# A change to a kernel

A Trainium2 kernel in raw Bass. Each change is traced through the code before it is run; then its result is given, and at the end why.

## The inputs

The reference program's inputs, by name, type and shape:

~~~text
x: float32 [16, 56, 128]
ctx_1024: float32 [16, 1500, 128]
fside_SxS2_0: float32 [56, 1500]
L0_attn_Wq: float32 [128, 128]
L0_attn_Wk: float32 [128, 128]
L0_attn_Wv: float32 [128, 128]
L0_attn_Wo: float32 [128, 128]
L0_xattn_W_q: float32 [128, 1024]
L0_xattn_W_k: float32 [128, 1024]
L0_xattn_W_v: float32 [128, 1024]
L0_xattn_W_out: float32 [1024, 128]
L0_xattn_b_out: float32 [128]
L0_ffn_gate_w: float32 [128, 8]
L0_ffn_w1: float32 [8, 128, 512]
L0_ffn_w2: float32 [8, 512, 128]
L1_attn_wq_c: float32 [128]
L1_attn_wq_b: float32 [128]
L1_attn_wk_c: float32 [128]
L1_attn_wk_b: float32 [128]
L1_attn_wv_c: float32 [128]
L1_attn_wv_b: float32 [128]
L1_attn_wo_c: float32 [128]
L1_attn_wo_b: float32 [128]
L1_xattn_W_q: float32 [128, 128]
L1_xattn_b_q: float32 [128]
L1_xattn_W_k: float32 [128, 128]
L1_xattn_b_k: float32 [128]
L1_xattn_W_v: float32 [128, 128]
L1_xattn_b_v: float32 [128]
L1_xattn_W_o: float32 [128, 128]
L1_xattn_b_o: float32 [128]
L1_ffn_Wg: float32 [128, 8]
L1_ffn_bg: float32 [8]
L1_ffn_Wt: float32 [128, 1]
L1_ffn_bt: float32 [1]
L1_ffn_W1: float32 [8, 128, 512]
L1_ffn_b1: float32 [8, 512]
L1_ffn_W2: float32 [8, 512, 128]
L1_ffn_b2: float32 [8, 128]
~~~

## The kernel

This version passes the check below. Parts that the changes do not touch are left out, as marked.

~~~python
import math
import numpy as np
import concourse.bass as bass
from concourse import mybir
from contextlib import ExitStack
B, S, D = 16, 56, 128
NTOK = B * S
HALF = NTOK // 2
HB = B // 2
NH = 16
HQ = NH * S
NT = HQ // 128
HD = D // NH
XD = 64
S2 = 1500
KC = 125
NC = S2 // KC
KB = 500
NKB = S2 // KB
E = 8
FF = 512
NF = FF // 128
CAP = 2 * S // E
EPS = 1e-5
THRESHOLD = 0.125
TROWS = (128, 2 * S)
GROUPS = ((4, 3), (4, 4))
GA = 4
QUAD = 4 * HD
WCOLS = E + 1
HL_COLS = 4 * S2 + 4 * HQ + 2 * NC * 128 + 6 * 512 + S2 + HQ
CONST_LOADS = 6
SA_LOADS, XA_LOADS, FFN_LOADS = 12, 9, 6 + B
def decoder_kernel(nc, t, out):
    fp32, fp32r = mybir.dt.float32, mybir.dt.float32r
    ALU, ACT, AX = mybir.AluOpType, mybir.ActivationFunctionType, mybir.AxisListType.X
    ctx = ExitStack()
    with ctx:
        def sb(name, shape, dt=fp32):
            return ctx.enter_context(nc.sbuf_tensor(name, shape, dt))
        def sem(name):
            return ctx.enter_context(nc.semaphore(name))
        ident = sb("ident", [128, 128])
        ones = sb("ones", [128, 128])
# ... lines 45 to 48 left out
        expert_mask = sb("expert_mask", [128, E])
# ... lines 50 to 61 left out
        b1 = sb("b1", [128, 2, E * NF])
        b2 = sb("b2", [128, D])
        X = sb("X", [128, NTOK])
        QO = sb("QO", [128, B, HQ])
# ... lines 66 to 76 left out
        HL = sb("HL", [128, HL_COLS], fp32r)
        hl_taken = [0]
        def halved(rows, cols):
            at = hl_taken[0]
            hl_taken[0] += cols
            assert hl_taken[0] <= HL_COLS, hl_taken
            return HL[0:rows, at:at + cols]
# ... lines 84 to 86 left out
        bias_rows = halved(128, S2)
        bias_sel = halved(128, HQ)
        w1 = [ctxT[:, i * FF:(i + 1) * FF] for i in range(2)]
        w2 = [ctxV[:, i * NF:(i + 1) * NF, :] for i in range(2)]
        k_now = vo_fold[:, :, :].rearrange("p h c -> p (h c)")[:, 4 * 128:4 * 128 + S2]
        hl_taken = [0]
        kH_flat, kL_flat = halved(128, S2), halved(128, S2)
        k_quad = [[halved(3 * QUAD, S2) for j in range(4)] for i in range(2)]
        q_quad_diag = [halved(3 * QUAD, HQ) for i in range(2)]
        def tile_prob(l, g, j):
            if l == 1 and g == 1 and j == 3:
                return ctxV[:, :, :].rearrange("p c d -> p (c d)")[0:TROWS[l], 0:S2]
            return prob[g][0:TROWS[l], j, :]
        hidden = prob[0][:, :, 0:NTOK]
        QO_flat = QO[:, :, :].rearrange("p b q -> p (b q)")
        taken = [0]
        def carve(rows, cols):
            at = taken[0]
            taken[0] += cols
            assert taken[0] <= B * HQ
            return QO_flat[0:rows, at:at + cols]
# ... lines 108 to 119 left out
        v_flat = carve(S, B * D)
        v_all = v_flat.rearrange("p (b d) -> p b d", b=B)
        v_now = [carve(S, D) for i in range(2)]
        sm_d = [carve(128, NT * S).rearrange("p (j s) -> p j s", j=NT) for i in range(2)]
        sm_p = [carve(128, NT * S + 128 - S) for i in range(2)]
        sm_pT = [carve(S, HQ) for i in range(2)]
        sm_stat = carve(128, 2 * 4 * NT).rearrange("p (i k j) -> p i k j", i=2, k=4)
        taken = [0]
        w_blk = carve(128, NTOK).rearrange("p (b s) -> p b s", b=B)
        w_blk_e = carve(128, 2 * NTOK).rearrange("p (a s) -> p a s", a=2)
        w_cols = carve(128, 2 * NTOK).rearrange("p (a s) -> p a s", a=2)
        gate = carve(S, B * WCOLS).rearrange("p (b e) -> p b e", b=B)
        gate2 = carve(S, B * E).rearrange("p (b e) -> p b e", b=B)
        routed = carve(S, B * E).rearrange("p (b e) -> p b e", b=B)
        gate_stat = carve(S, 4 * B).rearrange("p (k b) -> p k b", k=4)
        gT = carve(128, S)
        work, work2 = carve(128, 64), carve(128, 64)
        top8 = carve(128, 16).rearrange("p (r t) -> p r t", r=2)
        w_be = carve(128, S)
        prob0, prob1 = (prob[g][:, :, :].rearrange("p j n -> p (j n)") for g in range(2))
        XC, SQ, XN = (prob1[:, i * NTOK:(i + 1) * NTOK] for i in range(3))
# ... lines 141 to 143 left out
        PS = ctx.enter_context(nc.psum_tensor("PS", [128, 8, 512], fp32))
        PSF = PS[:, :, :].rearrange("p a b -> p (a b)")
        def two(bank):
            return PS[:, bank:bank + 2, 0:HALF]
        def halves(x):
            return x.rearrange("p (a b) -> p a b", a=2)
        ld_x, ld_const, ld_sa, ld_fold, ld_xa, ld_ffn, ld_bias = (
# ... lines 151 to 153 left out
        x_ready = sem("x_ready")
        ln_mean, ln_centred, ln_squared, ln_var, ln_std, xn_ready = (
            sem(n) for n in ("ln_mean", "ln_centred", "ln_squared", "ln_var", "ln_std", "xn_ready"))
        dve_step = sem("dve_step")
        pool_step = sem("pool_step")
        pool_count = [0]
        names = ("q k v qkv diag wo scores sub exp norm tr vnow trc pv att out").split()
        sa = [{n: sem(f"sa{l}_{n}") for n in names} for l in range(2)]
        fold_mm, fold_ev = sem("fold_mm"), sem("fold_ev")
        bias_split = sem("bias_split")
        names = ("q diag scores mx exp tr trc pv idiag inv invc norm out "
                 "qh trh tra stack kspl vspl kmm kev vmm vev vo wo qp qpa qpd").split()
        xa = [{n: sem(f"xa{l}_{n}") for n in names} for l in range(2)]
        ld_k = [sem(f"ld_k{l}") for l in range(2)]
        ld_v = sem("ld_v")
        names = ("logit gexp gsub gates gtr blk wsel wmm wcols h hact y ymul b2mm").split()
        ff = [{n: sem(f"ff{l}_{n}") for n in names} for l in range(2)]
        ld_w = [[sem(f"ld_w{l}{i}") for i in range(2)] for l in range(2)]
        class Chain:
            def __init__(self):
                self.count = 0
            def link(self, eng, ins):
                ins.then_inc(dve_step, 1)
                self.count = self.count + 1
                eng.wait_ge(dve_step, self.count)
        def norm_tensor(pe, n):
# ... lines 180 to 183 left out
            else:
                pe.wait_ge(x_ready, n)
            for h in range(2):
                mm = nc.tensor.matmul(PS[:, h, 0:HALF], mean_w[:, :], X[:, h * HALF:(h + 1) * HALF],
# ... lines 188 to 194 left out
        def norm_scalar(act, n):
            act.wait_ge(ln_centred, n + 1)
            nc.scalar.activation(SQ[:, :], XC[:, :], ACT.Square).then_inc(ln_squared, 1)
            act.wait_ge(ln_var, n + 1)
            nc.scalar.activation(halves(SQ[:, :]), two(2), ACT.Sqrt, bias=eps[:, 0:1]).then_inc(ln_std, 1)
        def norm_vector(dve, n, chain):
            dve.wait_ge(ln_mean, n + 1)
            nc.vector.tensor_tensor(halves(XC[:, :]), halves(X[:, :]), two(0), ALU.subtract)\
                .then_inc(ln_centred, 1)
            dve.wait_ge(ln_std, n + 1)
            chain.link(dve, nc.vector.reciprocal(SQ[:, :], SQ[:, :]))
            nc.vector.tensor_tensor(XN[:, :], XC[:, :], SQ[:, :], ALU.mult).then_inc(xn_ready, 1)
        def wait_past(eng, signal, b, back):
            if not isinstance(b, int) or b >= back:
                eng.wait_ge(signal, b - (back - 1))
        def live(b):
            return not isinstance(b, int) or 0 <= b < B
        def rounds(eng, step):
            for i in range(4):
                step(i, i % 2)
            with eng.Fori(4, B - 3, 2) as i:
                step(i, 0)
                step(i + 1, 1)
            for i in range(B - 2, B + 2):
                step(i, i % 2)
        def self_tensor(pe, l, n):
            m = sa[l]
            if l == 0:
                pe.wait_ge(ld_sa, 16 * SA_LOADS)
            pe.wait_ge(xn_ready, n + 1)
            for w in range(2):
                for h in range(2):
# ... lines 227 to 234 left out
            def scores(b, p):
                wait_past(pe, m["sub"], b, 2)
                pe.wait_ge(m["diag"], b + 1)
                for j in range(NT):
                    mm = nc.tensor.matmul(PS[:, p, j * S:(j + 1) * S], q_diag[p][:, j * 128:(j + 1) * 128],
                                          k_all[:, bass.ds(b * S, S)], start=True, stop=True)
                mm.then_inc(m["scores"], 1)
            def turn(b, p):
                pe.wait_ge(m["norm"], b + 1)
                base = (2 + 2 * p) * 512
                for j in range(NT):
                    mm = nc.tensor.transpose(PSF[:, base + j * 128:base + (j + 1) * 128],
                                             sm_p[p][:, j * S:j * S + 128], ident[:, :])
                mm.then_inc(m["tr"], 1)
            def await_values(b):
                pe.wait_ge(m["vnow"], b + 1)
                pe.wait_ge(m["trc"], b + 1)
                wait_past(pe, m["att"], b, 2)
            def values(b, p):
                for j in range(4):
                    r = slice(32 * j, 32 * j + 32)
                    mm = nc.tensor.matmul(PS[r, 6 + p, 0:4 * S], v_now[p][:, r],
                                          sm_pT[p][:, j * 4 * S:(j + 1) * 4 * S], start=True, stop=True)
                mm.then_inc(m["pv"], 1)
            scores(0, 0)
            scores(1, 1)
            def step(i, p):
                if live(i + 2):
                    scores(i + 2, p)
                if live(i - 2):
                    await_values(i - 2)
                if live(i - 1):
                    turn(i - 1, 1 - p)
                if live(i - 2):
                    values(i - 2, p)
# ... lines 270 to 276 left out
            mm.then_inc(m["out"], 1)
        def self_gpsimd(pool, l):
            m = sa[l]
            def diagonal(b, p):
                wait_past(pool, m["scores"], b, 2)
                q = q_all[:, bass.ds(b * S, S)].rearrange("p (a q) -> p a q", a=1)
                nc.gpsimd.tensor_tensor(
                    q_diag[p][:, :].rearrange("p (h q) -> p h q", h=NH), q.broadcast_to([128, NH, S]),
                    head_mask[:, :].rearrange("p (h a) -> p h a", a=1).broadcast_to([128, NH, S]),
                    ALU.mult).then_inc(m["diag"], 1)
            pool.wait_ge(m["qkv"], 1)
            diagonal(0, 0)
            diagonal(1, 1)
            pool.wait_ge(ld_sa, 16 * SA_LOADS)
            pool.wait_ge(m["qkv"], 3)
            nc.gpsimd.tensor_tensor(
                wo_quad,
                sa_w[l][:, 3, :].rearrange("p (a o) -> p a o", a=1).broadcast_to([128, 4, 128]),
                quad_mask[:, :].rearrange("p (h a) -> p h a", a=1).broadcast_to([128, 4, 128]),
                ALU.mult).then_inc(m["wo"], 1)
            with pool.Fori(2, B - 1, 2) as i:
                for k in range(2):
                    diagonal(i + k, k)
        def self_scalar(act, l):
            m = sa[l]
            def exps(b, p):
                act.wait_ge(m["sub"], b + 1)
                wait_past(act, m["norm"], b, 2)
                nc.scalar.activation(sm_d[p][:, :, :], sm_d[p][:, :, :], ACT.Exp).then_inc(m["exp"], 1)
            def copy_probs(b, p):
                act.wait_ge(m["tr"], b + 1)
                wait_past(act, m["pv"], b, 2)
                base = (2 + 2 * p) * 512
                nc.scalar.activation(sm_pT[p][:, 0:HQ], PSF[0:S, base:base + HQ], ACT.Copy).then_inc(m["trc"], 1)
            def take_values(b, p):
                wait_past(act, m["pv"], b, 2)
                nc.scalar.activation(v_now[p][:, :], v_flat[:, bass.ds(b * D, D)], ACT.Copy).then_inc(m["vnow"], 1)
            def copy_out(b, p):
                act.wait_ge(m["pv"], b + 1)
                nc.scalar.activation(att[:, bass.ds(b * 4 * S, 4 * S)], PS[:, 6 + p, 0:4 * S], ACT.Copy)\
                    .then_inc(m["att"], 1)
            act.wait_ge(m["qkv"], 3)
            exps(0, 0)
            def step(i, p):
                if live(i + 1):
                    exps(i + 1, 1 - p)
                if live(i - 2):
                    copy_out(i - 2, p)
                if live(i - 1):
                    take_values(i - 1, 1 - p)
                    copy_probs(i - 1, 1 - p)
# ... lines 328 to 359 left out
            def stat(p, k):
                return sm_stat[:, p, k, :]
            def spread(x):
                return x.rearrange("p (j a) -> p j a", a=1).broadcast_to([128, NT, S])
            def centre(b, p):
                dve.wait_ge(m["scores"], b + 1)
                sc = PS[:, p, 0:NT * S].rearrange("p (j k) -> p j k", j=NT)
                chain.link(dve, nc.vector.tensor_reduce(stat(p, 0), sc, AX, ALU.max))
                wait_past(dve, m["norm"], b, 2)
                nc.vector.tensor_tensor(sm_d[p][:, :, :], sc, spread(stat(p, 0)), ALU.subtract)\
                    .then_inc(m["sub"], 1)
            def normalise(b, p):
                dve.wait_ge(m["exp"], b + 1)
                chain.link(dve, nc.vector.tensor_reduce(stat(p, 1), sm_d[p][:, :, :], AX, ALU.add))
                chain.link(dve, nc.vector.reciprocal(stat(p, 2), stat(p, 1)))
                wait_past(dve, m["tr"], b, 2)
                nc.vector.tensor_tensor(sm_p[p][:, 0:NT * S].rearrange("p (j s) -> p j s", j=NT), sm_d[p][:, :, :], spread(stat(p, 2)), ALU.mult)\
                    .then_inc(m["norm"], 1)
            centre(0, 0)
            start = chain.count
            def step(i, p):
                if live(i):
                    chain.count = i * 3 + start
                if live(i + 1):
                    centre(i + 1, 1 - p)
                if live(i):
                    normalise(i, p)
# ... lines 387 to 393 left out
        def fold_tensor(pe):
            pe.wait_ge(ld_fold, 16 * 4)
            for k in range(8):
                odd, r = k // 2 % 2, slice(XD * (k // 2 % 2), XD * (k // 2 % 2) + XD)
                for j in range(4):
                    pair = 4 * (k % 2) + j
                    mm = nc.tensor.matmul(PS[:, k, j * 128:(j + 1) * 128], fold_in[r, 2 * (k // 4), pair, :],
                                          fold_in[r, 2 * (k // 4) + 1, pair, :], start=True, stop=True)
                mm.then_inc(fold_mm, 1)
        def fold_scalar(act):
            for k in range(8):
                act.wait_ge(fold_mm, k + 1)
                dst = (qk_fold, vo_fold)[k // 4][:, :, :].rearrange("p (g a) c -> p a g c", a=2)
                nc.scalar.activation(dst[:, k // 2 % 2, 4 * (k % 2):4 * (k % 2) + 4, :],
                                     PS[:, k, :].rearrange("p (h c) -> p h c", h=4), ACT.Copy,
                                     scale=XD ** -0.5 if k < 4 else 1.0).then_inc(fold_ev, 1)
        def bias_vector(dve, chain):
            f, s = prob0[:, 0:S2], prob0[:, S2:S2 + HQ]
            dve.wait_ge(ld_bias, 48)
            nc.vector.tensor_copy(bias_sel, s)
            chain.link(dve, nc.vector.tensor_copy(bias_rows, f))
            nc.vector.tensor_tensor(bias_rows[64:128, :], f[64:128, :], bias_rows[64:128, :].bitcast(fp32),
                                    ALU.subtract).then_inc(bias_split, 1)
        def by_scalar(g, k):
            return k % 3 == 0 or g == 0 and k % 3 == 2
        def slot_chunks(l, s):
            if s < GA:
                return 1, range(3 * s, 3 * s + 3)
            n = NC // GROUPS[l][1]
            return 0, range(n * (s - GA), n * (s - GA) + n)
        def copied(m, b, g, k):
            mine = [(h, c) for h in range(2) for c in range(NC) if by_scalar(h, c) == by_scalar(g, k)]
            return m["tra" if by_scalar(g, k) else "trc"], len(mine) * b + mine.index((g, k)) + 1
# ... lines 427 to 555 left out
            def products(b, par, g, k, first):
                if k >= 2:
                    product(b, par, g, k - 2)
                elif not first:
                    pb, pp, pg = (b, par, 0) if g else (b - 1, 1 - par, 1)
                    product(pb, pp, pg, NC - 2 + k)
                    if k == 1:
                        sums(pb, pg)
# ... lines 564 to 639 left out
            def once(x):
                o = ones[0:x.shape[0], 0:1]
                if len(x.shape) == 3:
                    o = o.rearrange("p (a b) -> p a b", a=1)
                return o.broadcast_to(list(x.shape))
            def link(ins):
                ins.then_inc(pool_step, 1)
                pool_count[0] = pool_count[0] + 1
                steps[0] += 1
                pool.wait_ge(pool_step, pool_count[0])
            def halve(hi, lo, x, last):
                link(nc.gpsimd.tensor_tensor(hi, x, once(x), ALU.mult))
                nc.gpsimd.tensor_tensor(lo, x, hi.bitcast(fp32), ALU.subtract).then_inc(last, 1)
# ... lines 653 to 690 left out
            def context(b):
                pool.wait_ge(ld_v, (b + 1) * 16)
                for i in range(3):
                    wait_past(pool, m["pv"], 2 * NC * b + 4 * i, 9)
                    c = slice(4 * i, 4 * i + 4)
                    halve(vH[0:KC, c, :], vL[0:KC, c, :], ctxV[0:KC, c, :], m["vspl"])
            def batch(b, par):
                if not (isinstance(b, int) and b == B - 1):
                    queries(b + 1, 1 - par)
                    keys(b + 1, 1 - par)
                if l == 0:
                    context(b)
# ... lines 703 to 719 left out
            def load(b):
                if l == 0:
                    wait_past(sp, m["kspl"], b, 1)
                else:
                    wait_past(sp, m["vmm"], 3 * b, 1)
                sp.dma_start(ctxT[:, :], t["ctx_T"][bass.ds(b, 1), :, :].rearrange("a p n -> (a p) n"))\
                    .then_inc(ld_k[l], 16)
                if l == 0:
                    wait_past(sp, m["vspl"], 3 * b, 1)
                    sp.dma_start(ctxV[0:KC, :, :],
                                 t["ctx_1024"][bass.ds(b, 1), :, :].rearrange("a (c p) d -> (a p) c d", p=KC))\
                        .then_inc(ld_v, 16)
# ... lines 732 to 747 left out
            def keys(b, piece):
                act.wait_ge(m["kmm"], NKB * b + piece + 1)
                if piece == 0:
                    wait_past(act, m["kspl"], NKB * b, 1)
                nc.scalar.activation(k_now[:, piece * KB:(piece + 1) * KB], PS[:, 7, 0:KB], ACT.Identity,
                                     bias=xa_bias[:, 1:2]).then_inc(m["kev"], 1)
# ... lines 754 to 780 left out
            def copy_inv(b, g):
                n = 128 * GROUPS[l][g] if l == 0 else TROWS[l]
                act.wait_ge(m["inv"], 2 * b + g + 1)
                wait_past(act, m["norm"], 2 * b + g, 1)
                nc.scalar.activation(inv_cols[:, 0:n], PS[:, 7, 0:n], ACT.Copy).then_inc(m["invc"], 1)
            def chunk(b, g, k, first):
                if l == 1 and k == 0 and not first:
                    copy_inv(*((b, 0) if g else (b - 1, 1)))
                copy_chunk(b, g, k)
                if l == 0 and k == 1 and not first:
                    copy_inv(*((b, 0) if g else (b - 1, 1)))
# ... lines 792 to 827 left out
        def cross_vector(dve, l, chain):
# ... lines 829 to 838 left out
            else:
                nc.vector.tensor_copy(wq_quad, xa_w[:, 0, :].rearrange("p (j a c) -> p j a c", j=4, a=1)
                                      .broadcast_to([128, 4, 3, QUAD])).then_inc(m["vo"], 1)
                for j in range(4):
                    dve.wait_ge(m["qp"], j + 1)
# ... lines 844 to 846 left out
            def values(b, par, piece):
                dve.wait_ge(m["vmm"], 3 * b + piece + 1)
                if piece == 0:
                    wait_past(dve, m["pv"], 2 * NC * b, 2 * NC + 1)
                nc.vector.tensor_tensor(
                    vals[par][0:KC, 4 * piece:4 * piece + 4, :],
                    PS[0:KC, 7, :].rearrange("p (c d) -> p c d", c=4),
                    xa_bv[0:KC, :].rearrange("p (a d) -> p a d", a=1).broadcast_to([KC, 4, D]),
                    ALU.add).then_inc(m["vev"], 1)
            def maxima(b, s):
                r = slice(0, TROWS[l])
                for j in range(NKB):
                    dve.wait_ge(m["scores"], NKB * (tiles * b + s) + j + 1)
                    ins = nc.vector.tensor_reduce(part_max[r, s % 2, j:j + 1], PS[r, j, 0:KB], AX, ALU.max)
                    if j < NKB - 1:
                        ins.then_inc(dve_step, 1)
                        chain.count = chain.count + 1
                chain.link(dve, ins)
                wait_past(dve, m["exp"], NKB * (tiles * b + s) + NKB - 1, NKB * tiles)
                nc.vector.tensor_reduce(neg_max[r, s:s + 1], part_max[r, s % 2, :], AX, ALU.max, negate=True)\
                    .then_inc(m["mx"], 1)
            def copy_chunk(b, g, k):
                at = 2 * NC * b + NC * g + k
                n = TROWS[l] * GROUPS[l][g]
                if l == 0:
                    dve.wait_ge(m["trh"], at + 1)
                    wait_past(dve, m["pv"], at, 3)
                    nc.vector.tensor_tensor(pL[k % 3][0:KC, 0:n], PS[0:KC, 3 + k % 2, 0:n],
                                            pH[k % 3][0:KC, 0:n].bitcast(fp32), ALU.subtract)\
                        .then_inc(m["trc"], 1)
                elif not by_scalar(g, k):
                    dve.wait_ge(m["tr"], at + 1)
                    wait_past(dve, m["pv"], at, 3)
                    nc.vector.tensor_copy(pT[k % 3][0:KC, 0:n], PS[0:KC, 3 + k % 2, 0:n]).then_inc(m["trc"], 1)
            def reciprocals(b, g):
# ... lines 882 to 887 left out
                nc.vector.tensor_tensor(
# ... lines 889 to 891 left out
                    row_inv[r, c].rearrange("p (j a) -> p j a", a=1).broadcast_to([n, size, n]),
                    ALU.mult).then_inc(m["idiag"], 1)
            def scale_out(b, g):
                dve.wait_ge(m["invc"], 2 * b + g + 1)
                dve.wait_ge(m["pv"], 2 * NC * b + NC * g + NC)
                n = 128 * GROUPS[l][g] if l == 0 else TROWS[l]
                dst = QO_flat[:, bass.ds(b * HQ + g * GA * 128, n)] if l == 0 else \
                    out_q[:, bass.ds(b * 4 * S + g * n, n)]
                nc.vector.tensor_tensor(dst, PS[:, 5 + g, 0:n], inv_cols[:, 0:n], ALU.mult).then_inc(m["norm"], 1)
            def chunk(b, g, k, first):
                copy_chunk(b, g, k)
                if k == 2 and not first:
                    scale_out(*((b, 0) if g else (b - 1, 1)))
                if k == NC - 1:
                    reciprocals(b, g)
            def queries(b, par, part):
                dve.wait_ge(m["qh"], b + 1)
                n = HQ // 2
                c = slice(part * n, part * n + n)
                nc.vector.tensor_tensor(qL[par][:, c], QO_flat[:, bass.ds(b * HQ + part * n, n)],
                                        qH[par][:, c].bitcast(fp32), ALU.subtract).then_inc(m["q"], 1)
            def batch(b, par):
                first = isinstance(b, int) and b == 0
# ... lines 915 to 949 left out
            nc.vector.scalar_tensor_tensor(halves(X[:, :]), two(0), bias, halves(X[:, :]), ALU.add, ALU.add)\
                .then_inc(x_ready, 1)
        def experts_tensor(pe, l, n):
            m = ff[l]
            ng = E if l == 0 else WCOLS
            pe.wait_ge(xn_ready, n + 1)
            if l == 0:
                pe.wait_ge(ld_ffn, 16 * FFN_LOADS)
            for b in range(B):
                mm = nc.tensor.matmul(PS[0:S, 6, b * ng:(b + 1) * ng], XN[:, b * S:(b + 1) * S],
                                      gate_w[l][:, 0:ng], start=True, stop=True)
            mm.then_inc(m["logit"], 1)
            pe.wait_ge(m["gates"], 1)
            nc.tensor.transpose(PS[:, 7, 0:S], routed[:, :, :].rearrange("p b e -> p (b e)"),
                                ident[0:S, 0:S]).then_inc(m["gtr"], 1)
            pe.wait_ge(m["blk"], 1)
            if l == 1:
                for a in range(2):
                    mm = nc.tensor.matmul(PS[:, 4 + a, 0:HALF], b2[:, :],
                                          w_blk[:, a * HB:(a + 1) * HB, :], start=True, stop=True)
                mm.then_inc(m["b2mm"], 1)
            def expert(e, par):
                pe.wait_ge(ld_w[l][par], (e // 2 + 1) * 32 if isinstance(e, int) else (e - par) * 16 + 32)
                for f in range(NF):
                    p = f % 2
                    wait_past(pe, m["hact"], NF * e + f, 2)
                    for a in range(2):
                        mm = nc.tensor.matmul(PS[:, 2 * p + a, 0:HALF], w1[par][:, f * 128:(f + 1) * 128],
                                              XN[:, a * HALF:(a + 1) * HALF], start=True, stop=True)
                    mm.then_inc(m["h"], 1)
                pe.wait_ge(m["wsel"], e + 1)
                wait_past(pe, m["wcols"], e, 1)
                for a in range(2):
                    mm = nc.tensor.matmul(PS[:, 6 + a, 0:HALF], ones[:, :],
                                          w_blk_e[:, par, a * HALF:(a + 1) * HALF], start=True, stop=True)
                mm.then_inc(m["wmm"], 1)
                if isinstance(e, int) and e == 0:
                    if l == 1:
                        pe.wait_ge(m["ymul"], 1)
                else:
                    pe.wait_ge(m["ymul"], e + l)
                for f in range(NF):
                    pe.wait_ge(m["hact"], NF * e + f + 1)
                    for a in range(2):
                        mm = nc.tensor.matmul(PS[:, 4 + a, 0:HALF], w2[par][:, f, :],
                                              hidden[:, f, a * HALF:(a + 1) * HALF],
                                              start=f == 0, stop=f == NF - 1)
                mm.then_inc(m["y"], 1)
            expert(0, 0)
            expert(1, 1)
            with pe.Fori(2, E - 1, 2) as i:
                expert(i, 0)
                expert(i + 1, 1)
        def experts_sync(sp, l):
            m = ff[l]
            def load(e, par):
                wait_past(sp, m["y"], e, 2)
                w1s = t["L0_ffn_w1" if l == 0 else "L1_ffn_W1"]
                w2s = t["L0_ffn_w2" if l == 0 else "L1_ffn_W2"]
                sp.dma_start(w1[par], w1s[bass.ds(e, 1), :, :].rearrange("a c f -> (a c) f"))\
                    .then_inc(ld_w[l][par], 16)
                sp.dma_start(w2[par], w2s[bass.ds(e, 1), :, :].rearrange("a (g p) d -> (a p) g d", p=128))\
                    .then_inc(ld_w[l][par], 16)
            if l == 0:
                sp.wait_ge(xa[0]["kspl"], B)
                sp.wait_ge(xa[0]["vspl"], 3 * B)
            else:
                sp.wait_ge(xa[1]["vmm"], 3 * B)
                sp.wait_ge(x_ready, 5)
            load(0, 0)
            load(1, 1)
            with sp.Fori(2, E - 1, 2) as i:
                load(i, 0)
                load(i + 1, 1)
        def experts_scalar(act, l):
            m = ff[l]
            func = ACT.Gelu if l == 0 else ACT.Gelu_apprx_tanh
            act.wait_ge(m["gsub"], 1)
            ins = nc.scalar.activation(gate[:, :, 0:E], gate[:, :, 0:E], ACT.Exp)
            if l == 1:
                ins = nc.scalar.activation(gate[:, :, E:WCOLS], gate[:, :, E:WCOLS], ACT.Exp, scale=-1.0)
            ins.then_inc(m["gexp"], 1)
            def expert(e, par):
                for f in range(NF):
                    act.wait_ge(m["h"], NF * e + f + 1)
                    if f == 0:
                        wait_past(act, m["y"], e, 1)
                    bias = b1[:, l, bass.ds(e * NF + f, 1)]
                    nc.scalar.activation(halves(hidden[:, f, :]), two(2 * (f % 2)), func, bias=bias)\
                        .then_inc(m["hact"], 1)
                act.wait_ge(m["wmm"], e + 1)
                wait_past(act, m["ymul"], e + l, 2 + l)
                nc.scalar.activation(halves(w_cols[:, par, :]), two(6), ACT.Copy).then_inc(m["wcols"], 1)
            expert(0, 0)
            expert(1, 1)
            with act.Fori(2, E - 1, 2) as i:
                expert(i, 0)
                expert(i + 1, 1)
        def experts_vector(dve, l, chain):
            m = ff[l]
            ng = E if l == 0 else WCOLS
            G = gate[:, :, 0:E]
            def per_batch(x):
                return x.rearrange("p (b a) -> p b a", a=1).broadcast_to([S, B, E])
            st = [gate_stat[:, k, :] for k in range(4)]
            dve.wait_ge(m["logit"], 1)
            logits = PS[0:S, 6, 0:B * ng].rearrange("p (b e) -> p b e", b=B)
            if l == 0:
                chain.link(dve, nc.vector.tensor_copy(G, logits))
            else:
                chain.link(dve, nc.vector.tensor_tensor(
                    gate[:, :, :], logits,
                    gate_b[:, :].rearrange("p (a e) -> p a e", a=1).broadcast_to([S, B, WCOLS]), ALU.add))
            chain.link(dve, nc.vector.tensor_reduce(st[0], G, AX, ALU.max))
            nc.vector.tensor_tensor(G, G, per_batch(st[0]), ALU.subtract).then_inc(m["gsub"], 1)
            dve.wait_ge(m["gexp"], 1)
            chain.link(dve, nc.vector.tensor_reduce(st[1], G, AX, ALU.add))
            chain.link(dve, nc.vector.reciprocal(st[2], st[1]))
            if l == 0:
                nc.vector.tensor_tensor(routed[:, :, :], G, per_batch(st[2]), ALU.mult).then_inc(m["gates"], 1)
            else:
                chain.link(dve, nc.vector.tensor_tensor(gate2[:, :, :], G, per_batch(st[2]), ALU.mult))
# ... lines 1072 to 1082 left out
                nc.vector.tensor_tensor(routed[:, :, :], gate2[:, :, :], per_batch(st[0]), ALU.mult)\
                    .then_inc(m["gates"], 1)
            dve.wait_ge(m["gtr"], 1)
            if l == 0:
                rest = CAP - 8
# ... lines 1088 to 1096 left out
                chain.link(dve, nc.vector.tensor_scalar(work[:, 0:S], work[:, 0:S], -1.0, None, ALU.is_equal))
                chain.link(dve, nc.vector.tensor_tensor(w_be[:, :], gT[:, :], work[:, 0:S], ALU.mult))
            else:
                chain.link(dve, nc.vector.tensor_copy(w_be[:, :], PS[:, 7, 0:S]))
            ins = nc.vector.tensor_tensor(
                w_blk[:, :, :], w_be[:, :].rearrange("p (a s) -> p a s", a=1).broadcast_to([128, B, S]),
                batch_mask[:, :].rearrange("p (b a) -> p b a", a=1).broadcast_to([128, B, S]), ALU.mult)
            ins.then_inc(m["blk"], 1)
            dve.wait_ge(m["blk"], 1)
            def select(e, par):
                wait_past(dve, m["wmm"], e, 2)
                nc.vector.tensor_scalar(w_blk_e[:, par, :], w_blk[:, :, :].rearrange("p b s -> p (b s)"),
                                        expert_mask[:, bass.ds(e, 1)], None, ALU.mult).then_inc(m["wsel"], 1)
            if l == 1:
                dve.wait_ge(m["b2mm"], 1)
                nc.vector.tensor_tensor(halves(X[:, :]), halves(X[:, :]), two(4), ALU.add).then_inc(m["ymul"], 1)
            select(0, 0)
            start = chain.count
            def expert(e, par, final=False):
                if not final:
                    select(e + 1, 1 - par)
                dve.wait_ge(m["y"], e + 1)
                dve.wait_ge(m["wcols"], e + 1)
                ins = nc.vector.tensor_tensor(halves(XC[:, :]), two(4), halves(w_cols[:, par, :]), ALU.mult)
                ins.then_inc(m["ymul"], 1)
                dve.wait_ge(m["ymul"], e + 1 + l)
                ins = nc.vector.tensor_tensor(X[:, :], X[:, :], XC[:, :], ALU.add)
                if final:
                    ins.then_inc(x_ready, 1)
                else:
                    chain.link(dve, ins)
            expert(0, 0)
            with dve.Fori(1, E - 2, 2) as i:
                chain.count = i + start
                expert(i, 1)
                expert(i + 1, 0)
            chain.count = start + E - 1
            expert(E - 1, 1, final=True)
        block = ctx.enter_context(nc.Block())
        @block.sync
        def _(sp):
            sp.dma_start(X[:, :], t["x_T"]).then_inc(ld_x, 16)
            for w, name in enumerate(("xa0_qT", "xa0_kT", "xa0_vT", "L0_xattn_W_out")):
                sp.dma_start(fold_in[:, w, :, :], t[name].rearrange("(g p) c -> p g c", p=128))\
                    .then_inc(ld_fold, 16)
            for w, name in enumerate(("sa0_q", "sa0_k", "sa0_v", "sa0_o")):
                sp.dma_start(sa_w[0][:, w, :], t[name]).then_inc(ld_sa, 16)
            for w, name in enumerate(("sa1_q", "sa1_k", "sa1_v", "sa1_o")):
                sp.dma_start(sa_w[1][:, w, :], t[name]).then_inc(ld_sa, 16)
            sp.wait_ge(consts_set, 2)
            sp.dma_start(prob0[0:S, 0:S2], t["fside_SxS2_0"]).then_inc(ld_bias, 16)
            sp.dma_start(prob0[64:64 + S, 0:S2], t["fside_SxS2_0"]).then_inc(ld_bias, 16)
            sp.dma_start(prob0[:, S2:S2 + HQ], t["bias_sel"]).then_inc(ld_bias, 16)
            cross_sync(sp, 0)
            experts_sync(sp, 0)
            cross_sync(sp, 1)
            experts_sync(sp, 1)
            sp.wait_ge(x_ready, 6)
            sp.dma_start(out, X[:, :]).then_inc(out_done, 16)
            sp.wait_ge(out_done, 16)
        @block.gpsimd
        def _(pool):
            pool.wait_ge(ld_const, 16 * CONST_LOADS)
            self_gpsimd(pool, 0)
            cross_gpsimd(pool, 0)
            self_gpsimd(pool, 1)
            cross_gpsimd(pool, 1)
        @block.scalar
        def _(act):
            act.dma_start(ident[:, :], t["ident"]).then_inc(ld_const, 16)
            act.dma_start(head_mask[:, :], t["head_mask"]).then_inc(ld_const, 16)
            act.dma_start(rope[:, :, :], t["rope"]).then_inc(ld_const, 16)
            act.dma_start(quad_mask[:, :], t["quad_mask"]).then_inc(ld_const, 16)
            act.dma_start(batch_mask[:, :], t["batch_mask"]).then_inc(ld_const, 16)
            act.dma_start(expert_mask[:, :], t["expert_mask"]).then_inc(ld_const, 16)
            act.dma_start(gate_w[0][:, 0:E], t["L0_ffn_gate_w"]).then_inc(ld_ffn, 16)
            act.dma_start(gate_w[1][:, 0:E], t["L1_ffn_Wg"]).then_inc(ld_ffn, 16)
            act.dma_start(gate_w[1][:, E:WCOLS], t["L1_ffn_Wt"]).then_inc(ld_ffn, 16)
            act.dma_start(gate_b[:, 0:E], t["L1_ffn_bg"].broadcast_to([S, E])).then_inc(ld_ffn, 16)
            act.dma_start(gate_b[:, E:WCOLS], t["L1_ffn_bt"].broadcast_to([S, 1])).then_inc(ld_ffn, 16)
            act.dma_start(b1[:, 1, :], t["b1_cols"]).then_inc(ld_ffn, 16)
            for b in range(B):
                act.dma_start(b2[b * E:(b + 1) * E, :], t["L1_ffn_b2"]).then_inc(ld_ffn, 16)
            for w, name in enumerate(("L1_attn_wq_b", "L1_attn_wk_b")):
                act.dma_start(sa_bias[:, w:w + 1], t[name]).then_inc(ld_sa, 16)
            act.dma_start(sa_bias[:, 3:4], t["L1_attn_wo_b"]).then_inc(ld_sa, 16)
            act.dma_start(sa_bv[:, :], t["sa_bv"].broadcast_to([128, D])).then_inc(ld_sa, 16)
            for w, name in enumerate(("xa1_q", "xa1_k", "xa1_v", "xa1_o")):
                act.dma_start(xa_w[:, w, :], t[name]).then_inc(ld_xa, 16)
            act.dma_start(xa_bq[:, :], t["xa_bq"]).then_inc(ld_xa, 16)
            for w, name in ((1, "L1_xattn_b_k"), (3, "L1_xattn_b_o"),
                            (4, "L0_xattn_b_out")):
                act.dma_start(xa_bias[:, w:w + 1], t[name]).then_inc(ld_xa, 16)
            act.dma_start(xa_bv[:, :], t["xa_bv"].broadcast_to([128, D])).then_inc(ld_xa, 16)
            act.wait_ge(consts_set, 1)
            fold_scalar(act)
            norm_scalar(act, 0)
            self_scalar(act, 0)
            norm_scalar(act, 1)
            cross_scalar(act, 0)
            norm_scalar(act, 2)
            act.wait_ge(ld_ffn, 16 * FFN_LOADS)
            experts_scalar(act, 0)
            norm_scalar(act, 3)
            self_scalar(act, 1)
            norm_scalar(act, 4)
            act.wait_ge(ld_xa, 16 * XA_LOADS)
            cross_scalar(act, 1)
            norm_scalar(act, 5)
            experts_scalar(act, 1)
        @block.tensor
        def _(pe):
            pe.wait_ge(ld_const, 16 * CONST_LOADS)
            fold_tensor(pe)
            norm_tensor(pe, 0)
            self_tensor(pe, 0, 0)
            norm_tensor(pe, 1)
            cross_tensor(pe, 0, 1)
            norm_tensor(pe, 2)
            experts_tensor(pe, 0, 2)
            norm_tensor(pe, 3)
            self_tensor(pe, 1, 3)
            norm_tensor(pe, 4)
            cross_tensor(pe, 1, 4)
            norm_tensor(pe, 5)
            experts_tensor(pe, 1, 5)
        @block.vector
        def _(dve):
            chain = Chain()
            nc.vector.memset(b1[:, 0, :], 0.0)
            nc.vector.memset(ones[:, :], 1.0)
            nc.vector.memset(mean_w[:, :], 1.0 / D)
            nc.vector.memset(eps[:, :], EPS).then_inc(consts_set, 1)
            nc.vector.memset(prob[0][:, 0, :], 0.0).then_inc(consts_set, 1)
            dve.wait_ge(ld_x, 16)
            norm_vector(dve, 0, chain)
            dve.wait_ge(ld_sa, 16 * SA_LOADS)
            self_vector(dve, 0, chain)
            bias_vector(dve, chain)
            norm_vector(dve, 1, chain)
            dve.wait_ge(ld_xa, 16 * XA_LOADS)
            cross_vector(dve, 0, chain)
            norm_vector(dve, 2, chain)
            dve.wait_ge(ld_ffn, 16 * FFN_LOADS)
            experts_vector(dve, 0, chain)
            norm_vector(dve, 3, chain)
            self_vector(dve, 1, chain)
            norm_vector(dve, 4, chain)
            cross_vector(dve, 1, chain)
            norm_vector(dve, 5, chain)
            experts_vector(dve, 1, chain)
def kernel(**inputs):
# ... lines 1249 to 1292 left out
    t = {k[3:]: nc.dram_tensor(k, a.shape, mybir.dt.from_np(a.dtype), kind="ExternalInput").ap()
         for k, a in arrays.items()}
    out = nc.dram_tensor("out_0", (D, NTOK), mybir.dt.float32, kind="ExternalOutput").ap()
# ... lines 1296 to 1300 left out
~~~

## The check

Each version is built for the chip and then run in the instruction-level simulator with its race detector on. The run must end, and the outputs must be finite and agree with the reference within bounds. A version can fail by a data race, a semaphore race, a deadlock, NaN or inf, wrong values, a read of memory that it has not written, or a refusal by the build. The simulator fills memory that was never written with NaN and refuses most reads of bytes that still belong to an earlier tile.

## Change 1, to the kernel above

~~~diff
--- before.py
+++ after.py
@@ -93,6 +93,13 @@
         kH_flat, kL_flat = halved(128, S2), halved(128, S2)
         k_quad = [[halved(3 * QUAD, S2) for j in range(4)] for i in range(2)]
         q_quad_diag = [halved(3 * QUAD, HQ) for i in range(2)]
+        hl_taken = [0]
+        xn_hl = [halved(128, NTOK) for i in range(2)]
+        w1_hl = [[halved(128, FF) for h in range(2)] for i in range(2)]
+        w2_hl = [[halved(128, FF) for h in range(2)] for i in range(2)]
+        hid_hl = [halved(128, NF * NTOK) for h in range(2)]
+        w_blk_hl = [halved(128, NTOK) for h in range(2)]
+        mask_cols = [halved(128, 128) for i in range(2)]
         def tile_prob(l, g, j):
             if l == 1 and g == 1 and j == 3:
                 return ctxV[:, :, :].rearrange("p c d -> p (c d)")[0:TROWS[l], 0:S2]
@@ -126,7 +133,6 @@
         sm_stat = carve(128, 2 * 4 * NT).rearrange("p (i k j) -> p i k j", i=2, k=4)
         taken = [0]
         w_blk = carve(128, NTOK).rearrange("p (b s) -> p b s", b=B)
-        w_blk_e = carve(128, 2 * NTOK).rearrange("p (a s) -> p a s", a=2)
         w_cols = carve(128, 2 * NTOK).rearrange("p (a s) -> p a s", a=2)
         gate = carve(S, B * WCOLS).rearrange("p (b e) -> p b e", b=B)
         gate2 = carve(S, B * E).rearrange("p (b e) -> p b e", b=B)
@@ -166,7 +172,7 @@
         xa = [{n: sem(f"xa{l}_{n}") for n in names} for l in range(2)]
         ld_k = [sem(f"ld_k{l}") for l in range(2)]
         ld_v = sem("ld_v")
-        names = ("logit gexp gsub gates gtr blk wsel wmm wcols h hact y ymul b2mm").split()
+        names = ("logit gexp gsub gates gtr blk xsp bsp w1sp w2sp wsel wmm wcols h hact hhi hlo y ymul b2mm").split()
         ff = [{n: sem(f"ff{l}_{n}") for n in names} for l in range(2)]
         ld_w = [[sem(f"ld_w{l}{i}") for i in range(2)] for l in range(2)]
         class Chain:
@@ -968,42 +974,86 @@
                     mm = nc.tensor.matmul(PS[:, 4 + a, 0:HALF], b2[:, :],
                                           w_blk[:, a * HB:(a + 1) * HB, :], start=True, stop=True)
                 mm.then_inc(m["b2mm"], 1)
-            def expert(e, par):
-                pe.wait_ge(ld_w[l][par], (e // 2 + 1) * 32 if isinstance(e, int) else (e - par) * 16 + 32)
-                for f in range(NF):
-                    p = f % 2
-                    wait_past(pe, m["hact"], NF * e + f, 2)
-                    for a in range(2):
-                        mm = nc.tensor.matmul(PS[:, 2 * p + a, 0:HALF], w1[par][:, f * 128:(f + 1) * 128],
-                                              XN[:, a * HALF:(a + 1) * HALF], start=True, stop=True)
-                    mm.then_inc(m["h"], 1)
+            def three_passes(dst, a_hl, b_hl, first, last):
+                nc.tensor.matmul(dst, a_hl[0], b_hl[0], start=first, stop=False)
+                nc.tensor.matmul(dst, a_hl[0], b_hl[1], start=False, stop=False)
+                return nc.tensor.matmul(dst, a_hl[1], b_hl[0], start=False, stop=last)
+            def hidden_product(e, par, f):
+                if f == 0:
+                    pe.wait_ge(m["w1sp"], e + 1)
+                wait_past(pe, m["hact"], NF * e + f, 2)
+                for a in range(2):
+                    mm = three_passes(PS[:, 2 * (f % 2) + a, 0:HALF],
+                                      [w[:, f * 128:(f + 1) * 128] for w in w1_hl[par]],
+                                      [x[:, a * HALF:(a + 1) * HALF] for x in xn_hl], True, True)
+                mm.then_inc(m["h"], 1)
+            def gates_product(e, par):
                 pe.wait_ge(m["wsel"], e + 1)
                 wait_past(pe, m["wcols"], e, 1)
                 for a in range(2):
-                    mm = nc.tensor.matmul(PS[:, 6 + a, 0:HALF], ones[:, :],
-                                          w_blk_e[:, par, a * HALF:(a + 1) * HALF], start=True, stop=True)
+                    for h in range(2):
+                        mm = nc.tensor.matmul(PS[:, 6 + a, 0:HALF], mask_cols[par],
+                                              w_blk_hl[h][:, a * HALF:(a + 1) * HALF], start=h == 0, stop=h == 1)
                 mm.then_inc(m["wmm"], 1)
-                if isinstance(e, int) and e == 0:
-                    if l == 1:
-                        pe.wait_ge(m["ymul"], 1)
-                else:
-                    pe.wait_ge(m["ymul"], e + l)
+            def output_product(e, par, f):
+                if f == 0:
+                    pe.wait_ge(m["w2sp"], e + 1)
+                    if isinstance(e, int) and e == 0:
+                        if l == 1:
+                            pe.wait_ge(m["ymul"], 1)
+                    else:
+                        pe.wait_ge(m["ymul"], e + l)
+                pe.wait_ge(m["hlo"], NF * e + f + 1)
+                for a in range(2):
+                    at = f * NTOK + a * HALF
+                    mm = three_passes(PS[:, 4 + a, 0:HALF],
+                                      [w[:, f * 128:(f + 1) * 128] for w in w2_hl[par]],
+                                      [x[:, at:at + HALF] for x in hid_hl], f == 0, f == NF - 1)
+                mm.then_inc(m["y"], 1)
+            def step(e, par, final=False):
+                gates_product(e, par)
                 for f in range(NF):
-                    pe.wait_ge(m["hact"], NF * e + f + 1)
-                    for a in range(2):
-                        mm = nc.tensor.matmul(PS[:, 4 + a, 0:HALF], w2[par][:, f, :],
-                                              hidden[:, f, a * HALF:(a + 1) * HALF],
-                                              start=f == 0, stop=f == NF - 1)
-                mm.then_inc(m["y"], 1)
-            expert(0, 0)
-            expert(1, 1)
-            with pe.Fori(2, E - 1, 2) as i:
-                expert(i, 0)
-                expert(i + 1, 1)
+                    if not final:
+                        hidden_product(e + 1, 1 - par, f)
+                    output_product(e, par, f)
+            pe.wait_ge(m["xsp"], 1)
+            for f in range(NF):
+                hidden_product(0, 0, f)
+            pe.wait_ge(m["bsp"], 1)
+            step(0, 0)
+            step(1, 1)
+            with pe.Fori(2, E - 3, 2) as i:
+                step(i, 0)
+                step(i + 1, 1)
+            step(E - 2, 0)
+            step(E - 1, 1, final=True)
+        def experts_gpsimd(pool, l):
+            m = ff[l]
+            pool.wait_ge(x_ready, 2 if l == 0 else 5)
+            def halve(hl, x, signal):
+                nc.gpsimd.tensor_tensor(hl[0], x, ones[:, 0:1].broadcast_to([128, FF]), ALU.mult)\
+                    .then_inc(pool_step, 1)
+                pool_count[0] = pool_count[0] + 1
+                pool.wait_ge(pool_step, pool_count[0])
+                nc.gpsimd.tensor_tensor(hl[1], x, hl[0].bitcast(fp32), ALU.subtract).then_inc(signal, 1)
+            def weights(e, par):
+                pool.wait_ge(ld_w[l][par], (e // 2 + 1) * 32 if isinstance(e, int) else (e - par) * 16 + 32)
+                wait_past(pool, m["h"], NF * e, NF + 1)
+                halve(w1_hl[par], w1[par], m["w1sp"])
+                wait_past(pool, m["y"], NF * e, NF + 1)
+                halve(w2_hl[par], w2[par].rearrange("p g d -> p (g d)"), m["w2sp"])
+            weights(0, 0)
+            weights(1, 1)
+            start = pool_count[0]
+            with pool.Fori(2, E - 1, 2) as i:
+                pool_count[0] = (i - 2) * 2 + start
+                weights(i, 0)
+                weights(i + 1, 1)
+            pool_count[0] = start + 2 * (E - 2)
         def experts_sync(sp, l):
             m = ff[l]
             def load(e, par):
-                wait_past(sp, m["y"], e, 2)
+                wait_past(sp, m["w2sp"], e, 2)
                 w1s = t["L0_ffn_w1" if l == 0 else "L1_ffn_W1"]
                 w2s = t["L0_ffn_w2" if l == 0 else "L1_ffn_W2"]
                 sp.dma_start(w1[par], w1s[bass.ds(e, 1), :, :].rearrange("a c f -> (a c) f"))\
@@ -1029,28 +1079,50 @@
             if l == 1:
                 ins = nc.scalar.activation(gate[:, :, E:WCOLS], gate[:, :, E:WCOLS], ACT.Exp, scale=-1.0)
             ins.then_inc(m["gexp"], 1)
-            def expert(e, par):
-                for f in range(NF):
-                    act.wait_ge(m["h"], NF * e + f + 1)
-                    if f == 0:
-                        wait_past(act, m["y"], e, 1)
-                    bias = b1[:, l, bass.ds(e * NF + f, 1)]
-                    nc.scalar.activation(halves(hidden[:, f, :]), two(2 * (f % 2)), func, bias=bias)\
-                        .then_inc(m["hact"], 1)
+            def gelu(e, f):
+                act.wait_ge(m["h"], NF * e + f + 1)
+                wait_past(act, m["hlo"], NF * e + f, NF)
+                bias = b1[:, l, bass.ds(e * NF + f, 1)]
+                nc.scalar.activation(halves(hidden[:, f, :]), two(2 * (f % 2)), func, bias=bias)\
+                    .then_inc(m["hact"], 1)
+            def high(e, f):
+                act.wait_ge(m["hact"], NF * e + f + 1)
+                wait_past(act, m["y"], NF * e + f, NF)
+                nc.scalar.activation(hid_hl[0][:, f * NTOK:(f + 1) * NTOK], hidden[:, f, :], ACT.Copy)\
+                    .then_inc(m["hhi"], 1)
+            def copy_gates(e, par):
                 act.wait_ge(m["wmm"], e + 1)
                 wait_past(act, m["ymul"], e + l, 2 + l)
                 nc.scalar.activation(halves(w_cols[:, par, :]), two(6), ACT.Copy).then_inc(m["wcols"], 1)
-            expert(0, 0)
-            expert(1, 1)
-            with act.Fori(2, E - 1, 2) as i:
-                expert(i, 0)
-                expert(i + 1, 1)
+            def step(e, par, final=False):
+                if not final:
+                    gelu(e + 1, 0)
+                high(e, NF - 1)
+                copy_gates(e, par)
+                if not final:
+                    for f in range(1, NF):
+                        gelu(e + 1, f)
+                        high(e + 1, f - 1)
+            gelu(0, 0)
+            for f in range(1, NF):
+                gelu(0, f)
+                high(0, f - 1)
+            step(0, 0)
+            step(1, 1)
+            with act.Fori(2, E - 3, 2) as i:
+                step(i, 0)
+                step(i + 1, 1)
+            step(E - 2, 0)
+            step(E - 1, 1, final=True)
         def experts_vector(dve, l, chain):
             m = ff[l]
             ng = E if l == 0 else WCOLS
             G = gate[:, :, 0:E]
             def per_batch(x):
                 return x.rearrange("p (b a) -> p b a", a=1).broadcast_to([S, B, E])
+            dve.wait_ge(xn_ready, 3 if l == 0 else 6)
+            chain.link(dve, nc.vector.tensor_copy(xn_hl[0], XN[:, :]))
+            nc.vector.tensor_tensor(xn_hl[1], XN[:, :], xn_hl[0].bitcast(fp32), ALU.subtract).then_inc(m["xsp"], 1)
             st = [gate_stat[:, k, :] for k in range(4)]
             dve.wait_ge(m["logit"], 1)
             logits = PS[0:S, 6, 0:B * ng].rearrange("p (b e) -> p b e", b=B)
@@ -1103,19 +1175,31 @@
                 batch_mask[:, :].rearrange("p (b a) -> p b a", a=1).broadcast_to([128, B, S]), ALU.mult)
             ins.then_inc(m["blk"], 1)
             dve.wait_ge(m["blk"], 1)
+            flat = w_blk[:, :, :].rearrange("p b s -> p (b s)")
+            chain.link(dve, nc.vector.tensor_copy(w_blk_hl[0], flat))
+            nc.vector.tensor_tensor(w_blk_hl[1], flat, w_blk_hl[0].bitcast(fp32), ALU.subtract)\
+                .then_inc(m["bsp"], 1)
             def select(e, par):
                 wait_past(dve, m["wmm"], e, 2)
-                nc.vector.tensor_scalar(w_blk_e[:, par, :], w_blk[:, :, :].rearrange("p b s -> p (b s)"),
-                                        expert_mask[:, bass.ds(e, 1)], None, ALU.mult).then_inc(m["wsel"], 1)
+                nc.vector.tensor_copy(mask_cols[par], expert_mask[:, bass.ds(e, 1)].broadcast_to([128, 128]))\
+                    .then_inc(m["wsel"], 1)
+            def low(e, f):
+                dve.wait_ge(m["hhi"], NF * e + f + 1)
+                at = slice(f * NTOK, (f + 1) * NTOK)
+                nc.vector.tensor_tensor(hid_hl[1][:, at], hidden[:, f, :], hid_hl[0][:, at].bitcast(fp32),
+                                        ALU.subtract).then_inc(m["hlo"], 1)
             if l == 1:
                 dve.wait_ge(m["b2mm"], 1)
                 nc.vector.tensor_tensor(halves(X[:, :]), halves(X[:, :]), two(4), ALU.add).then_inc(m["ymul"], 1)
             select(0, 0)
             start = chain.count
-            def expert(e, par, final=False):
+            def step(e, par, final=False):
+                low(e, NF - 1)
                 if not final:
                     select(e + 1, 1 - par)
-                dve.wait_ge(m["y"], e + 1)
+                    for f in range(NF - 1):
+                        low(e + 1, f)
+                dve.wait_ge(m["y"], NF * e + NF)
                 dve.wait_ge(m["wcols"], e + 1)
                 ins = nc.vector.tensor_tensor(halves(XC[:, :]), two(4), halves(w_cols[:, par, :]), ALU.mult)
                 ins.then_inc(m["ymul"], 1)
@@ -1125,13 +1209,15 @@
                     ins.then_inc(x_ready, 1)
                 else:
                     chain.link(dve, ins)
-            expert(0, 0)
+            for f in range(NF - 1):
+                low(0, f)
+            step(0, 0)
             with dve.Fori(1, E - 2, 2) as i:
                 chain.count = i + start
-                expert(i, 1)
-                expert(i + 1, 0)
+                step(i, 1)
+                step(i + 1, 0)
             chain.count = start + E - 1
-            expert(E - 1, 1, final=True)
+            step(E - 1, 1, final=True)
         block = ctx.enter_context(nc.Block())
         @block.sync
         def _(sp):
@@ -1159,8 +1245,10 @@
             pool.wait_ge(ld_const, 16 * CONST_LOADS)
             self_gpsimd(pool, 0)
             cross_gpsimd(pool, 0)
+            experts_gpsimd(pool, 0)
             self_gpsimd(pool, 1)
             cross_gpsimd(pool, 1)
+            experts_gpsimd(pool, 1)
         @block.scalar
         def _(act):
             act.dma_start(ident[:, :], t["ident"]).then_inc(ld_const, 16)
~~~

### Trace

1. The hunks in order.
   - HL is re-carved from column 0 into `xn_hl`, `w1_hl`, `w2_hl`, `hid_hl`, `w_blk_hl` and `mask_cols`.
   - `w_blk_e` leaves the QO carve, so later names shift down.
   - The names xsp, bsp, w1sp, w2sp, hhi and hlo join `ff`.
   - PE: `three_passes` in banks 0-3 and 4-5, gates in 6-7, with a pipelined `step`.
   - Pool: new `experts_gpsimd`, with pool_step counts.
   - Sync: `load` waits on w2sp instead of y.
   - ScalarE: `gelu`, `high`, `copy_gates`.
   - VectorE: the `xn_hl` split, the `w_blk_hl` split, `select` into `mask_cols`, `low`, and y awaited at NF*e+NF.
   - Two new calls on the Pool queue.

2. HL space. HL_COLS = 6000 + 3584 + 3072 + 3072 + 1500 + 896 = 18124. The new carve takes 1792 + 2048 + 2048 + 7168 + 1792 + 256 = 15104, so the assert holds and HL does not grow. The printed semaphores add up to roughly 156, below the 256 on the core, of which some are reserved.

3. Can the new HL names land on operands that cross attention still reads? Pool starts with `pool.wait_ge(x_ready, 2 if l == 0 else 5)`. `x_ready` counts self, cross, experts, self, cross, experts, so 2 and 5 follow the cross output that VectorE adds after PE's last cross matmul. VectorE writes `xn_hl` after xn_ready 3 or 6, later still. In the other direction, Pool reaches cross layer 1 only after qkv of self layer 1, which needs x_ready 3. Both directions are ordered.

4. Pool counts. `weights` makes two pool_step increments. `start` is taken after experts 0 and 1. At i=2 the count is start, at i=4 start+4, at i=6 start+8, and the end value start+2*6 = start+12 matches six experts. The high half is waited for before the low half reads it. What `cross_gpsimd` leaves in `pool_count` is not printed.

5. Weight buffers. `w1_hl[0]` is rewritten for e=2 after h >= 8-4 = 4, that is, all four hidden products of expert 0. `w2_hl[0]` follows y >= 4, with y now rising once per f. For e=7 the values are h >= 24 and y >= 24, the end of expert 5, the previous user of slot 1. The raw slots: `load(2)` waits for w2sp >= 1, raised by the last read of `w2[0]`, which each core makes after its share of the `w1[0]` reads. The ld_w thresholds are 32, 64, 96, 128 per parity, and the next pair is issued only after Pool passed the previous one, so no mixed increments can satisfy a wait.

6. PE operands. `three_passes` takes fp32r on both sides, 128 by 448, one bank per output. `start` is set on the first pass of f=0 only for banks 4 and 5, and `stop` on the last pass of f=3. Hidden products between them use banks 0-3, so by the Trainium skill's PSUM page they clear no bits of the open group. The gates product sums mask[k]*w_blk[k,n] over k, which equals the old product of ones with the masked block.

7. Is `mask_cols` overwritten too soon? `select(2)` waits for wmm >= 1, the end of gates_product(0). PE reads after wsel >= e+1, and after bsp for `w_blk_hl`. `xn_hl` is covered by xsp. `xn_hl[1]` and `w_blk_hl[1]` each read a high half behind a `chain.link`.

8. Hidden slots, with n = 4e+f. `gelu` waits for hlo >= n-3, so `low` of n-4 has read `hidden`, and its own wait on hhi places `high` before it. `high` waits for y >= n-3, so PE is finished with the old halves. `low` writes after hhi >= n+1, hence after the same y. For n=4 these are hlo >= 1 and y >= 1; for n=31 both are 28. `hidden_product` waits for hact >= n-1, which frees its bank pair.

9. `w_cols` in layer 1 looks short: at e=2 `wait_past(act, m["ymul"], e + l, 2 + l)` gives ymul >= 1, while expert 0's multiply is count 2. Does anything else order it? Before `copy_gates(2)` ScalarE runs `gelu(3, 0)`, which waits for hlo >= 9. That increment is `low(2, 0)`, issued in VectorE's step 1 after step 0 chained its add, which itself waited for ymul >= 2. For the final e=7 there is no gelu, but `high(7, 3)` waits for y >= 28, and PE's output_product(6, 0) waited for ymul >= 7, the multiply of expert 5. Those longer paths order the write.

10. Deadlock, first trip. ScalarE does gelu 0-3 of expert 0 with high 0-2, then needs h >= 5 and hlo >= 1. PE gives h=5 from hidden(1,0), needing hact >= 3 and w1sp >= 2; w1sp 2 needs no y or h. Then output(0,0) needs hlo >= 1. ScalarE does gelu(1,0), high(0,3), copy_gates(0) with wmm=1 already raised, gelu(1,1) on h=6, and high(1,0) on y >= 1. hidden(1,2) needs hact >= 5, present. `gelu(1,3)` wants h=8 and hlo >= 4: hidden(1,3) follows output(0,2), which needs hlo >= 3, and `low(0,3)` needs hhi=4. VectorE reaches y >= 4 after low(1,2), whose high waits for y >= 3. No cycle appears.

11. Middle and last trips. PE and ScalarE loop i=2,4 (steps 2-5), then steps 6 and 7. VectorE does step 0, i=1,3,5 (steps 1-6), then 7. hidden(2,0) needs w1sp >= 3, which needs load(2) (w2sp >= 1) and h >= 4, both earlier. Each VectorE step but the final one has one chain link, so `chain.count = i + start` still holds. The final step waits for hhi 32, y 32 and wcols 8; hhi 32 and wcols 8 are produced without it, and y 32 needs the `low(7, 3)` that the step issues before it waits on y.

12. The y count changed from 8 to 32 per layer. The printed waits on y are all rewritten. The tail of `cross_sync`, where layer 1's first load into `ctxT` is ordered against Pool's last reads of `w1`, is left out. A wait there on y at 8 would now pass early; a wait on x_ready would not. The printed lines do not decide this.

13. Carve shift. `w_cols`, `gate` and later names move down 1792 columns inside QO. They are written by VectorE or ScalarE after the cross output, and layer 1's self buffers follow x_ready 3. Total use shrinks, and no printed reader of `w_blk_e` remains.

14. Weighing. Nothing printed fails. The riskiest new access is `high` rewriting `hid_hl` under PE, closed by `wait_past(act, m["y"], NF * e + f, NF)`. The remaining doubt is an unseen wait on y or an unseen pool count. The forecast is a pass.

Verdict before the run: it passes the check (chance of passing: 78 in 100).

### Result

The version passed the check.

## Why change 1 passed

A near version failed with a data race:

~~~text
RaceCondition: Single-core race (core 0)
READ(prob_b) without proper synchronization with prior op WRITE(prob_b) which is DVE instruction #1114, but this READ is only synchronized with DVE instructions through #1113.
Prior Instruction I-10828 : DVE TensorTensor wait:S[dve_step]>=454 out=[dt.float32@prob_b_set+1792:[[4500, 128], [1, 896]]] in=[dt.float32@prob_b_set:[[4500, 128], [1, 896]], dt.float32@prob_b_set+896:[[4500, 128], [1, 896]]] op=AluOpType.mult  update:S[xn_ready]++1
Current Instruction I-10830 : DVE TensorCopy wait:S[ld_ffn]>=352 out=[dt.float32r@HL_set:[[18124, 128], [1, 896]]] in=[dt.float32@prob_b_set+1792:[[4500, 128], [1, 896]]]  update:S[dve_step]++1
~~~

From that version to this one:

~~~diff
--- before.py
+++ after.py
@@ -1121,4 +1121,5 @@
             def per_batch(x):
                 return x.rearrange("p (b a) -> p b a", a=1).broadcast_to([S, B, E])
+            dve.wait_ge(xn_ready, 3 if l == 0 else 6)
             chain.link(dve, nc.vector.tensor_copy(xn_hl[0], XN[:, :]))
             nc.vector.tensor_tensor(xn_hl[1], XN[:, :], xn_hl[0].bitcast(fp32), ALU.subtract).then_inc(m["xsp"], 1)
~~~

The place that could most easily break is the new split of `XN` at the head of `experts_vector`. `norm_vector` ends with an `XN` write that is not chained: it only does `.then_inc(xn_ready, 1)`. The next VectorE work now reads that tensor: `nc.vector.tensor_copy(xn_hl[0], XN[:, :])`. The line that orders the pair is `dve.wait_ge(xn_ready, 3 if l == 0 else 6)`. Norm 2 makes the third increment and norm 5 the sixth, so both values are exact. The high half is then linked before the subtraction reads it.

The near version lacks only that wait. Its message names the pair: I-10828 writes `prob_b_set+1792` (`XN`) and raises `xn_ready`; I-10830 copies it into `HL_set`, waiting only for `ld_ffn` at 352 = 16 * 22. Those loads say nothing about the norm. The copy stands in layer 0; the layer 1 case is not run.

In the kernel before the change, VectorE did not read `XN` here. Its first read was of the logits, behind `dve.wait_ge(m["logit"], 1)`.

The deciding rule, that program order on VectorE does not make a read after a write safe, comes from the message and from the Trainium skill's VectorE page, which measured stale tails on trn2. This pair on a chip is not run.

The trace in hindsight. The forecast was right. The fault of the near version sits where step 3 says "VectorE writes `xn_hl` after xn_ready 3 or 6": the count is right, but the step uses it for the reuse of HL and never says that the same wait orders VectorE's own `XN` write before its read. Step 7 covers only the later link. Step 14 ranked `high` over `hid_hl` as riskiest; that wait holds too. Step 9 closed a threshold that looks short by a longer path, and its numbers recount. Steps 4 and 12 left open the count from `cross_gpsimd` and the tail of `cross_sync`; the pass settles both for the simulator.

To carry over. When a change makes VectorE read a tensor that its own previous instruction wrote for another engine, check for an explicit drain or a wait that covers that write (here on its semaphore at the exact count), because queue order alone does not protect the read.
